# Convolution tap tables rebuilt as a three-part bf16 split stacked on partitions, with the expert loop's Vector work reordered

A Trainium2 kernel in raw Bass, reviewed for correctness before it was run.

## The reference

~~~python
import numpy as np
import jax
import jax.numpy as jnp
def _softmax(x, axis=-1):
    return jax.nn.softmax(x, axis=axis)
def _gelu(x):
    return jax.nn.gelu(x, approximate=True)
def _silu(x):
    return jax.nn.silu(x)
def _sigmoid(x):
    return jax.nn.sigmoid(x)
def _layernorm(x, axis=-1, eps=1e-05):
    m = jnp.mean(x, axis=axis, keepdims=True)
    v = jnp.var(x, axis=axis, keepdims=True)
    return (x - m) / jnp.sqrt(v + eps)
def _scatter_add(tgt, idx, src, axis=0):
    return tgt.at[idx].add(src)
def _segment_sum(src, seg, n):
    return jax.ops.segment_sum(src, seg, n)
kernel_name = 'mk_metaformer_d1_conv_nchw512_r2_cfd832'
def setup_inputs(seed: int=0):
    np.random.seed(seed)
    _w = jnp.asarray
    def _rec_inputs():
        import jax
        import jax.numpy as jnp
        _gk = jax.random.key(seed)
        x = -0.0001905 + 1 * jax.random.normal(jax.random.fold_in(_gk, 1), (128, 256, 9, 9), jnp.float32)
        return x
    x = _rec_inputs()
    def _L0_conv_setup():
        import jax, jax.numpy as jnp
        import numpy as np
        BS, C, H, W = (128, 256, 9, 9)
        D = 9
        SPA_HEAD = 32
        HW = H * W
        EPS = 1e-05
        def _bn(x, p, axis=1):
            g, b, m, v = p
            sh = [1] * x.ndim
            sh[axis] = -1
            return (x - m.reshape(sh)) * (g.reshape(sh) * jax.lax.rsqrt(v.reshape(sh) + EPS)) + b.reshape(sh)
        def _conv2d(x, w, groups=1):
            return jax.lax.conv_general_dilated(x, w, (1, 1), 'SAME', dimension_numbers=('NCHW', 'OIHW', 'NCHW'), feature_group_count=groups)
        key = jax.random.key(seed)
        ks = list(jax.random.split(key, 16))
        def rn(k, shape, s=0.05):
            return (jax.random.normal(k, shape) * s).astype(jnp.float32)
        def bnp(k, c):
            k1, k2, k3, k4 = jax.random.split(k, 4)
            g = jax.random.uniform(k1, (c,), minval=0.5, maxval=1.5)
            v = jax.random.uniform(k4, (c,), minval=0.5, maxval=1.5)
            return jnp.stack([g, rn(k2, (c,)), rn(k3, (c,)), v]).astype(jnp.float32)
        return {'x': jax.random.normal(ks[0], (BS, C, H, W), jnp.float32), 'alpha': jnp.full((1,), 0.5, jnp.float32), 'sa_key_w': rn(ks[1], (C, 1, 3, 3)), 'sa_key_bn': bnp(ks[2], C), 'sa_att_w1': rn(ks[3], (C, 2 * C // SPA_HEAD, 1, 1)), 'sa_att_bn': bnp(ks[4], C), 'sa_att_w2': rn(ks[5], (SPA_HEAD, C // SPA_HEAD, 1, 1)), 'sa_att_b2': rn(ks[6], (SPA_HEAD,)), 'se_key_w': rn(ks[7], (HW, 1, D)), 'se_key_b': rn(ks[8], (HW,)), 'se_att_w1': rn(ks[9], (HW, 2 * HW)), 'se_att_bn': bnp(ks[10], HW), 'se_att_w2': rn(ks[11], (D, HW)), 'se_att_b2': rn(ks[12], (D,)), 'se_val_w': rn(ks[13], (C, 1, 3, 3)), 'se_val_b': rn(ks[14], (C,))}
    _L0_conv_all = _L0_conv_setup()
    _L0_conv_in = {k: v for k, v in _L0_conv_all.items() if k in ('alpha', 'sa_key_w', 'sa_key_bn', 'sa_att_w1', 'sa_att_bn', 'sa_att_w2', 'sa_att_b2', 'se_key_w', 'se_key_b', 'se_att_w1', 'se_att_bn', 'se_att_w2', 'se_att_b2', 'se_val_w', 'se_val_b')}
    del _L0_conv_all
    def _L0_ffn_setup():
        import jax, jax.numpy as jnp
        import numpy as np
        B, S, D, H, E = (4, 1024, 256, 512, 8)
        key = jax.random.key(seed)
        ks = jax.random.split(key, 4)
        x = jax.random.normal(ks[0], (B, S, D), jnp.float32)
        Wr = jax.random.normal(ks[1], (E, D), jnp.float32) * 0.02
        br = jnp.zeros((E,), jnp.float32)
        W1 = jax.random.normal(ks[2], (E, D, H), jnp.float32) * 0.02
        b1 = jnp.zeros((E, H), jnp.float32)
        W2 = jax.random.normal(ks[3], (E, H, D), jnp.float32) * 0.02
        b2 = jnp.zeros((E, D), jnp.float32)
        return {'x': x, 'Wr': Wr, 'br': br, 'W1': W1, 'b1': b1, 'W2': W2, 'b2': b2}
    _L0_ffn_all = _L0_ffn_setup()
    _L0_ffn_in = {k: v for k, v in _L0_ffn_all.items() if k in ('Wr', 'br', 'W1', 'b1', 'W2', 'b2')}
    del _L0_ffn_all
    return {'x': x, 'L0_conv_alpha': _L0_conv_in['alpha'], 'L0_conv_sa_key_w': _L0_conv_in['sa_key_w'], 'L0_conv_sa_key_bn': _L0_conv_in['sa_key_bn'], 'L0_conv_sa_att_w1': _L0_conv_in['sa_att_w1'], 'L0_conv_sa_att_bn': _L0_conv_in['sa_att_bn'], 'L0_conv_sa_att_w2': _L0_conv_in['sa_att_w2'], 'L0_conv_sa_att_b2': _L0_conv_in['sa_att_b2'], 'L0_conv_se_key_w': _L0_conv_in['se_key_w'], 'L0_conv_se_key_b': _L0_conv_in['se_key_b'], 'L0_conv_se_att_w1': _L0_conv_in['se_att_w1'], 'L0_conv_se_att_bn': _L0_conv_in['se_att_bn'], 'L0_conv_se_att_w2': _L0_conv_in['se_att_w2'], 'L0_conv_se_att_b2': _L0_conv_in['se_att_b2'], 'L0_conv_se_val_w': _L0_conv_in['se_val_w'], 'L0_conv_se_val_b': _L0_conv_in['se_val_b'], 'L0_ffn_Wr': _L0_ffn_in['Wr'], 'L0_ffn_br': _L0_ffn_in['br'], 'L0_ffn_W1': _L0_ffn_in['W1'], 'L0_ffn_b1': _L0_ffn_in['b1'], 'L0_ffn_W2': _L0_ffn_in['W2'], 'L0_ffn_b2': _L0_ffn_in['b2']}
def reference(x, L0_conv_alpha, L0_conv_sa_key_w, L0_conv_sa_key_bn, L0_conv_sa_att_w1, L0_conv_sa_att_bn, L0_conv_sa_att_w2, L0_conv_sa_att_b2, L0_conv_se_key_w, L0_conv_se_key_b, L0_conv_se_att_w1, L0_conv_se_att_bn, L0_conv_se_att_w2, L0_conv_se_att_b2, L0_conv_se_val_w, L0_conv_se_val_b, L0_ffn_Wr, L0_ffn_br, L0_ffn_W1, L0_ffn_b1, L0_ffn_W2, L0_ffn_b2):
    import jax
    import jax.numpy as jnp
    def _L0_conv_ref(x, alpha, sa_key_w, sa_key_bn, sa_att_w1, sa_att_bn, sa_att_w2, sa_att_b2, se_key_w, se_key_b, se_att_w1, se_att_bn, se_att_w2, se_att_b2, se_val_w, se_val_b):
        import jax, jax.numpy as jnp
        import numpy as np
        BS, C, H, W = (128, 256, 9, 9)
        D = 9
        SPA_HEAD = 32
        HW = H * W
        EPS = 1e-05
        def _bn(x, p, axis=1):
            g, b, m, v = p
            sh = [1] * x.ndim
            sh[axis] = -1
            return (x - m.reshape(sh)) * (g.reshape(sh) * jax.lax.rsqrt(v.reshape(sh) + EPS)) + b.reshape(sh)
        def _conv2d(x, w, groups=1):
            return jax.lax.conv_general_dilated(x, w, (1, 1), 'SAME', dimension_numbers=('NCHW', 'OIHW', 'NCHW'), feature_group_count=groups)
        bs, c, h, w = x.shape
        hw = h * w
        k = x.reshape(bs, c, hw).transpose(0, 2, 1)
        k1 = jax.lax.conv_general_dilated(k, se_key_w, (1,), [(D // 2, D // 2)], dimension_numbers=('NCH', 'OIH', 'NCH'), feature_group_count=hw) + se_key_b[None, :, None]
        k1 = k1.transpose(0, 2, 1).reshape(bs, c, h, w)
        q_flat = x.reshape(bs, 1, c * hw)
        k_flat = k1.reshape(bs, 1, c * hw)
        kq = jnp.stack([q_flat, k_flat], axis=2).reshape(bs, 2 * hw, c)
        a = jax.nn.relu(_bn(jnp.einsum('oi,bic->boc', se_att_w1, kq), se_att_bn))
        a = jnp.einsum('oi,bic->boc', se_att_w2, a) + se_att_b2[None, :, None]
        a = jax.nn.softmax(a, axis=1)
        v = _conv2d(x, se_val_w, groups=c) + se_val_b[None, :, None, None]
        pad_v = jnp.pad(v, ((0, 0), (D // 2, D // 2), (0, 0), (0, 0)))
        v_win = jnp.stack([pad_v[:, k0:k0 + c] for k0 in range(D)], axis=2)
        out1 = jnp.einsum('bcdhw,bdc->bchw', v_win, a) + k1
        k1s = jax.nn.relu(_bn(_conv2d(x, sa_key_w, groups=c), sa_key_bn))
        kq2 = jnp.stack([k1s, x], axis=2).reshape(bs, 2 * c, h, w)
        a2 = jax.nn.relu(_bn(_conv2d(kq2, sa_att_w1, groups=SPA_HEAD), sa_att_bn))
        a2 = _conv2d(a2, sa_att_w2, groups=SPA_HEAD) + sa_att_b2[None, :, None, None]
        a2 = jax.nn.softmax(a2.reshape(bs, SPA_HEAD, hw), axis=-1)
        k2 = jnp.broadcast_to(a2[:, :, None, :], (bs, SPA_HEAD, c // SPA_HEAD, hw)).reshape(bs, c, hw)
        out2 = k1s + (k2 * x.reshape(bs, c, hw)).reshape(bs, c, h, w)
        return alpha * out1 + (1.0 - alpha) * out2
    def _L0_ffn_ref(x, Wr, br, W1, b1, W2, b2):
        import jax, jax.numpy as jnp
        import numpy as np
        B, S, D, H, E = (4, 1024, 256, 512, 8)
        b, s, d = x.shape
        n = b * s
        e = Wr.shape[0]
        xf = x.reshape(n, d)
        logits = xf @ Wr.T + br
        probs = jax.nn.softmax(logits, axis=-1)
        top2_prob, top2_idx = jax.lax.top_k(probs, 2)
        comb = jnp.zeros((n, e), x.dtype).at[jnp.arange(n)[:, None], top2_idx].add(top2_prob)
        h = jax.nn.gelu(jnp.einsum('nd,edh->enh', xf, W1) + b1[:, None, :], approximate=False)
        o = jnp.einsum('enh,ehd->end', h, W2) + b2[:, None, :]
        y = jnp.einsum('ne,end->nd', comb, o)
        return y.reshape(b, s, d)
    def _gn(v, G=32, eps=1e-05):
        B_, C_, H_, W_ = v.shape
        g = v.reshape(B_, G, C_ // G, H_, W_)
        m = jnp.mean(g, axis=(2, 3, 4), keepdims=True)
        s = jnp.var(g, axis=(2, 3, 4), keepdims=True)
        return ((g - m) / jnp.sqrt(s + eps)).reshape(v.shape)
    def _ln_c(v, eps=1e-06):
        m = jnp.mean(v, axis=1, keepdims=True)
        s = jnp.var(v, axis=1, keepdims=True)
        return (v - m) / jnp.sqrt(s + eps)
    def _ln_t(v, eps=1e-05):
        m = jnp.mean(v, axis=-1, keepdims=True)
        s = jnp.var(v, axis=-1, keepdims=True)
        return (v - m) / jnp.sqrt(s + eps)
    def _to_tokens(v):
        B_, C_, H_, W_ = v.shape
        return v.reshape(B_, C_, H_ * W_).transpose(0, 2, 1)
    def _from_tokens(t, like):
        B_, C_, H_, W_ = like.shape
        return t.transpose(0, 2, 1).reshape(B_, C_, H_, W_)
    x = x + _L0_conv_ref(_ln_c(x), L0_conv_alpha, L0_conv_sa_key_w, L0_conv_sa_key_bn, L0_conv_sa_att_w1, L0_conv_sa_att_bn, L0_conv_sa_att_w2, L0_conv_sa_att_b2, L0_conv_se_key_w, L0_conv_se_key_b, L0_conv_se_att_w1, L0_conv_se_att_bn, L0_conv_se_att_w2, L0_conv_se_att_b2, L0_conv_se_val_w, L0_conv_se_val_b)
    t = _to_tokens(x)
    t = t + _L0_ffn_ref(_ln_t(t), L0_ffn_Wr, L0_ffn_br, L0_ffn_W1, L0_ffn_b1, L0_ffn_W2, L0_ffn_b2)
    x = _from_tokens(t, x)
    return x
_drawn_inputs = setup_inputs
def setup_inputs(seed=0):
    import zlib
    import numpy as np
    out = dict(_drawn_inputs(seed))
    spreads = {'L0_ffn_br': (0.0, 0.346), 'L0_ffn_b1': (0.0, 0.8), 'L0_ffn_b2': (0.0, 0.314)}
    factors = {'L0_conv_sa_att_w1': 40.628,
     'L0_conv_sa_att_w2': 37.856,
     'L0_conv_sa_att_b2': 64.0,
     'L0_conv_se_att_w1': 8.0,
     'L0_conv_se_att_w2': 8.0,
     'L0_conv_se_att_b2': 45.282,
     'L0_conv_se_val_b': 6.583,
     'L0_ffn_W1': 2.829}
    for name, (base, spread) in spreads.items():
        noise = np.random.default_rng([zlib.crc32(name.encode()), seed]).standard_normal(out[name].shape)
        drawn = base * np.exp(spread * noise) if base else spread * noise
        out[name] = jnp.asarray(drawn.astype(out[name].dtype))
    for name, factor in factors.items():
        out[name] = (out[name] * factor).astype(out[name].dtype)
    return out
~~~

## The kernel before

This version passed the check below.

Parts that the change does not touch are left out, as marked.

~~~python
import concourse.bass as bass
from concourse import mybir
from contextlib import ExitStack
BS, C, H, W = 128, 256, 9, 9
HW = H * W
HALVES = C // 128
D = 9
EXPERTS, HID = 8, 512
BN_EPS, LN_C_EPS, LN_T_EPS = 1e-5, 1e-6, 1e-5
G = 4
GROUPS = BS // G
PAIRS = GROUPS // 2
TOK = G * HW
SUB = TOK // 3
KB = HID // 128
QUAD = 4
QUADS = C // QUAD
DEPTH = 4
CHUNK = 32
WSCALE = 64.0
SLOTS = 256
REGION = BS * HW + SLOTS
TILES = -(-(2 * BS * HW + EXPERTS * (SLOTS - 1)) // (2 * SLOTS)) * 2
BAND0, BAND1 = 132, 160
ZLEN = 264
BAND1_START = 96
CREDIT = 2
CREDITED = """k1_c k1_ev v_c ks_c pt_c e_c x1_c fin_c gel_c cv_p mb_p tr_c tq_p st_v0 st_v1 st_v2 st_v3 lg_p raw_p msk_c t_c band_p
              w2_p xft_c lgr_c rl_p sent0 sent1 yst0 yst1 yo_c back_p""".split()
def metaformer_kernel(nc, x, taps, tap_bn, tap_rows, toeplitz_mask, ident, band_masks, rot_masks, zstrings,
                      key_bias, se_w1, se_bn, se_w2, sa_w1, sa_bn, sa_w2, sa_b2, alpha, router, router_bias,
                      lower, before, region_start, turn, ffn_w1, ffn_b1, ffn_w2, ffn_b2, out):
    fp32, fp16 = mybir.dt.float32, mybir.dt.float16
    ALU, ACT, AX = mybir.AluOpType, mybir.ActivationFunctionType, mybir.AxisListType
    ctx = ExitStack()
    with ctx:
        def sb(name, shape, dt=fp32):
            return ctx.enter_context(nc.sbuf_tensor(name, shape, dt))
        def sem(name):
            return ctx.enter_context(nc.semaphore(name))
        def dram(name, shape):
            return nc.dram_tensor(name, shape, fp32, kind="Internal").ap()
        xn_d, k1_d, v_d, ks_d = (dram(n, [BS, C * HW]) for n in ("xn_d", "k1_d", "v_d", "ks_d"))
        rows_d = dram("rows_d", [EXPERTS * REGION + SLOTS, C])
        y_d = dram("y_d", [TILES * SLOTS, C])
        u_d = dram("u_d", [HW, 128, 136])
        ident_s = sb("ident_s", [128, 128])
        band_s = sb("band_s", [128, BAND0 + BAND1])
        rot_s = sb("rot_s", [128, 8])
        alpha_s = sb("alpha_s", [128, 2])
        se_w1_s = sb("se_w1_s", [HW, 2, HW])
        se_w2_s = sb("se_w2_s", [HW + 1, D])
        se_bn_s = sb("se_bn_s", [HW, 4])
        se_ab = sb("se_ab", [HW, 3])
        sa_w1_s = sb("sa_w1_s", [128, HALVES, 2, 128])
        sa_w2_s = sb("sa_w2_s", [128, HALVES, 128])
        sa_bn_s = sb("sa_bn_s", [128, HALVES, 4])
        sa_ab = sb("sa_ab", [128, HALVES, 3])
        sa_b2_s = sb("sa_b2_s", [128, HALVES])
        router_s = sb("router_s", [128, HALVES, EXPERTS])
        router_bias_s = sb("router_bias_s", [128, EXPERTS])
        lower_s = sb("lower_s", [128, EXPERTS * EXPERTS])
        b1_s = sb("b1_s", [128, EXPERTS * KB])
        before_s = sb("before_s", [128, 128])
        ones_s = sb("ones_s", [128, 128])
        region_s = sb("region_s", [128, EXPERTS])
        turn_s = sb("turn_s", [1, TILES])
        big = sb("big", [128, C * HW])
        pool_ = sb("pool_", [128, C * HW])
        cursor = [0]
        def take(parts, *dims):
            n = 1
            for d in dims:
                n *= d
            a = pool_[0:parts, cursor[0]:cursor[0] + n]
            cursor[0] += n
            assert cursor[0] <= C * HW
            names = "abcde"[:len(dims)]
            if len(dims) > 1:
                a = a.rearrange(f"p ({' '.join(names)}) -> p {' '.join(names)}",
                                **{m: d for m, d in zip(names, dims)})
            return a
        aux = sb("aux", [128, 4608])
        aux_at = [0]
        def take_aux(parts, *dims, dt=fp32):
            n = 1
            for d in dims:
                n *= d
            words = n if dt != fp16 else n // 2
            a = aux[0:parts, aux_at[0]:aux_at[0] + words]
            aux_at[0] += words
            assert aux_at[0] <= 4608
            a = a if dt == fp32 else a.bitcast(dt)
            names = "abcde"[:len(dims)]
            if len(dims) > 1:
                a = a.rearrange(f"p ({' '.join(names)}) -> p {' '.join(names)}",
                                **{m: d for m, d in zip(names, dims)})
            return a
        stats = take_aux(128, 4, HW)
        u_s = take_aux(128, 3, 136)
        xp_s = take_aux(128, 3, C)
        xt_s = take_aux(128, 3, C)
        kb_s = take_aux(128, HW)
        ps = ctx.enter_context(nc.psum_tensor("ps", [128, 8, 512], fp32))
        cursor[0] = 0
        mask_s = take(11, HW, HW + 1)
        m_s = take(HW + 1, CHUNK, 2, HW)
        taps_s = take(11, 2, C)
        tapc_s = take(11, 2, CHUNK)
        tapbn_s = take(11, 2, C)
        taprow_s = take(11, 2)
        xq_s = take(128, 2, QUAD, HW)
        pt_s = take(HW + 1, 2, QUAD, BS)
        v_s = take(128, DEPTH, QUAD, HW)
        ks_s = take(128, DEPTH, QUAD, HW)
        cursor[0] = 0
        kq_s = take(HW, 2, 2, G, C)
        xc_s, vc_s, kc_s, xr_s, kr_s = (take(128, 2, HALVES, G, HW) for _ in range(5))
        a_s = take(HW + 1, 2, G, C)
        lg_s = take(128, G * 4, D)
        st_s = take(128, 4, G * 4)
        ap_s = take(128, G * 4, 15)
        t1_s = take(128, G * 4, 32)
        ar_s = take(128, G * 4, 16)
        arx_s = take(128, G * 4, 128)
        a0_s = take(128, G, BAND0)
        a1_s = take(128, G, BAND1)
        a2_s = take(128, HALVES, TOK)
        e_s = take(128, 2, HALVES, G, HW)
        sm_s = take(128, 2, 4, HALVES * G)
        cursor[0] = 0
        w1_s = take(128, EXPERTS * 2 * HID).bitcast(fp16).rearrange("p (s n) -> p s n", s=2)
        w2_s = take(128, EXPERTS * KB * C).bitcast(fp16).rearrange("p (s n) -> p s n", s=2)
        b2_s = take(128, EXPERTS * C)
        rin_s = take(128, 2, 2, C)
        yo_s = take(128, 2, 2, C)
        stage_s = rin_s.rearrange("p a b c -> p a (b c)")
        i32, u32 = mybir.dt.int32, mybir.dt.uint32
        pos_s = sb("pos_s", [SUB, GROUPS * 6])
        wt_s = sb("wt_s", [SUB, GROUPS * 6])
        idx_s = sb("idx_s", [SUB, 2, 6], u32)
        base_s = sb("base_s", [SUB, EXPERTS])
        til_s = sb("til_s", [SUB, 4, EXPERTS])
# ... lines 144 to 160 left out
        aux_at[0] = 0
        xh_s = take_aux(128, 2, 2, HALVES * SLOTS, dt=fp16)
        hf_s = take_aux(128, KB * SLOTS)
        hh_s = take_aux(128, 2, 2, KB, SLOTS, dt=fp16)
        aux_at[0] = 0
        got_s = take_aux(SUB, 2, 6, C)
        mix_s = take_aux(SUB, 3, C)
        names = """tapc_c settle_g settle_v settle_p var_c root_c win_out w_in x_in norm xn_out k1_out u_in xp_c
                   tr_c xt_c k1_c k1_ev tab_in tab_c xq_c rk_in0 rk_in1 mb_p mb_e0 mb_e1 tq_p pt_c cv_p
                   v_c ks_c r1_c st_v0 st_v1 st_v2 st_v3 ch_d ch_g kq_in0 kq_in1 c_in0 c_in1 v_in0 v_in1 t_c se1_p a_c lg_p lgs_c ex_c ar_c
# ... lines 171 to 174 left out
        S = {n: sem(n) for n in names}
        def by_pixel(buf):
            return buf[:, :].rearrange("b (c p) -> b p c", p=HW)
        def by_channel(buf):
            return buf[:, :].rearrange("b (c p) -> b c p", p=HW)
        chan = 8
        W_IN = 16 * 19
        block = ctx.enter_context(nc.Block())
        @block.sync
        def _(sp):
            sp.dma_start(big[:, :], x).then_inc(S["x_in"], 16)
            n = 0
            for dst, src in ((ident_s[:, :], ident), (band_s[:, :], band_masks), (rot_s[:, :], rot_masks),
                             (alpha_s[:, 0:1], alpha), (se_w1_s[:, :, :], se_w1), (se_w2_s[:, :], se_w2),
                             (se_bn_s[:, :], se_bn), (sa_w1_s[:, :, :, :], sa_w1), (sa_w2_s[:, :, :], sa_w2),
                             (sa_bn_s[:, :, :], sa_bn), (sa_b2_s[:, :], sa_b2), (router_s[:, :, :], router),
                             (router_bias_s[:, :], router_bias), (lower_s[:, :], lower), (b1_s[:, :], ffn_b1),
                             (before_s[:, :], before),
                             (region_s[:, :], region_start), (turn_s[:, :], turn), (kb_s[:, :], key_bias)):
                sp.dma_start(dst, src).then_inc(S["w_in"], 16)
                n += 1
            assert 16 * n == W_IN
            sp.wait_ge(S["norm"], 1)
            sp.dma_start(xn_d, big[:, :]).then_inc(S["xn_out"], 16)
            window = bass.AP(zstrings.tensor, 127, [[ZLEN, HW], [-1, 128], [1, 136]])
            sp.dma_start(u_d, window).then_inc(S["win_out"], 16)
            sp.wait_ge(S["win_out"], 16)
            with sp.Fori(0, HW // 3) as i:
                sp.wait_ge(S["k1_c"], i + CREDIT)
                src = u_d[bass.ds(i * 3, 3), :, :].rearrange("t c j -> c t j")
                sp.dma_start(u_s[:, :, :], src).then_inc(S["u_in"], 16)
            sp.wait_ge(S["k1_ev"], HW // 3 + CREDIT)
            sp.dma_start(k1_d, pool_[:, :]).then_inc(S["k1_out"], 16)
            sp.wait_ge(S["k1_out"], 16)
            sp.wait_ge(S["xn_out"], 16)
            for dst, src in ((mask_s, toeplitz_mask), (taps_s, taps), (tapbn_s, tap_bn), (taprow_s, tap_rows)):
                sp.dma_start(dst, src).then_inc(S["tab_in"], 16)
            with sp.Fori(0, QUADS // DEPTH) as i:
                for k in range(DEPTH):
                    q = i * DEPTH + k
                    cols = bass.ds(q * (QUAD * HW), QUAD * HW)
                    for dst, src, made in ((v_d, v_s, "v_c"), (ks_d, ks_s, "ks_c")):
                        sp.wait_ge(S[made], q + 1 + CREDIT)
                        sp.dma_start(dst[:, cols].rearrange("b (c p) -> b c p", p=HW),
                                     src[:, k]).then_inc(S[f"st_v{k}"], 16)
            for k in range(DEPTH):
                sp.wait_ge(S[f"st_v{k}"], 32 * (QUADS // DEPTH) + CREDIT)
            def load_pair(i, first=False):
                for par in range(2):
                    g = i * 2 + par
                    rows = bass.ds(g * G, G)
                    if not first:
                        sp.wait_ge(S["se1_p"], 2 * g - 2)
                    for k, src in enumerate((xn_d, k1_d)):
                        sp.dma_start(kq_s[:, par, k],
                                     src[rows, :].rearrange("b (i j) -> i b j", j=C)).then_inc(S[f"kq_in{par}"], 16)
                    if not first:
                        sp.wait_ge(S["t_c"], g - 1 + CREDIT)
                    for dst, src, come in ((kc_s, ks_d, "c_in"), (xc_s, xn_d, "c_in"), (kr_s, k1_d, "rk_in"),
                                           (xr_s, x, "rk_in")):
                        for h in range(HALVES):
                            sp.dma_start(dst[:, par, h],
                                         src[rows, h * 128 * HW:(h + 1) * 128 * HW]
                                         .rearrange("b (c p) -> c b p", p=HW)).then_inc(S[f"{come}{par}"], 16)
            load_pair(0, first=True)
            with sp.Fori(1, PAIRS) as i:
                load_pair(i)
            sp.wait_ge(S["x1_c"], GROUPS + CREDIT)
            sp.dma_start(b2_s, bass.AP(ffn_b2.tensor, 0, [[0, 128], [1, EXPERTS * C]])).then_inc(S["b2_in"], 16)
            for n in range(EXPERTS * 4):
                e, second, k = n // 4, (n // 2) % 2, n % 2
                if n >= 2:
                    sp.wait_ge(S["wlo_c"], n - 1)
                sp.dma_start(stage_s[:, n % 2], (ffn_w2 if second else ffn_w1)[e, k]).then_inc(S[f"wst_in{n % 2}"], 16)
            sp.wait_ge(S["base_c"], 1)
            for e in range(EXPERTS):
# ... lines 251 to 291 left out
        def _(pe):
# ... lines 293 to 311 left out
            def turn_quad(q, par):
# ... lines 313 to 317 left out
                last.then_inc(S["tq_p"], 1)
            per_chunk = CHUNK // QUAD
            with pe.Fori(0, C // CHUNK) as i:
                turn_quad(i * per_chunk, 0)
                pe.wait_ge(S["ks_c"], i * per_chunk + CREDIT)
                pe.wait_ge(S["tapc_c"], i + 1)
                for n in range(9):
                    if n >= 2:
# ... lines 326 to 328 left out
                    for m in range(9):
                        last = nc.tensor.matmul(flat[:, m * 2 * CHUNK:(m + 1) * 2 * CHUNK].rearrange("p (v c) -> p v c", v=2),
                                                mask_s[:, n * 9 + m, :],
                                                tapc_s[:, :, :],
                                                start=True, stop=True)
                    last.then_inc(S["mb_p"], 1)
                for k in range(per_chunk):
# ... lines 336 to 342 left out
                    if k >= 2:
                        pe.wait_ge(S["ks_c"], q - 1 + CREDIT)
                    b0 = 6 if par == 0 else 2
                    for c in range(QUAD):
                        o = ps[:, b0 + c // 2, (c % 2) * 2 * HW:(c % 2 + 1) * 2 * HW]
# ... lines 348 to 523 left out
        def _(dve):
            done = {"before": 0, "links": 0, "roots": 0}
            def link(ins):
                done["links"] += 1
                ins.then_inc(S["ch_d"], 1)
                dve.wait_ge(S["ch_d"], done["before"] + done["links"])
            def inverse_root(var, eps, scale, dst):
                nc.vector.tensor_scalar(dst, var, scale, eps, ALU.mult, ALU.add).then_inc(S["var_c"], 1)
                done["roots"] += 1
                dve.wait_ge(S["root_c"], done["roots"])
                link(nc.vector.reciprocal(dst, dst))
            dve.wait_ge(S["w_in"], W_IN)
            for p, ab in ((se_bn_s[:, :].unsqueeze(1), se_ab[:, :].unsqueeze(1)), (sa_bn_s, sa_ab)):
                gg, bb, mm, vv = (p[:, :, k:k + 1] for k in range(4))
                inverse_root(vv, BN_EPS, 1.0, ab[:, :, 0:1])
                link(nc.vector.tensor_tensor(ab[:, :, 0:1], ab[:, :, 0:1], gg, ALU.mult))
                link(nc.vector.tensor_tensor(ab[:, :, 2:3], ab[:, :, 0:1], mm, ALU.mult))
                link(nc.vector.tensor_tensor(ab[:, :, 1:2], bb, ab[:, :, 2:3], ALU.subtract))
            link(nc.vector.tensor_scalar(alpha_s[:, 1:2], alpha_s[:, 0:1], -1.0, 1.0, ALU.mult, ALU.add))
            dve.wait_ge(S["x_in"], 16)
            link(nc.vector.reduce_sum(stats[:, 0, :], by_pixel(big), axis=AX.X))
            link(nc.vector.tensor_scalar(stats[:, 0, :], stats[:, 0, :], 1.0 / C, None, ALU.mult))
            link(nc.vector.tensor_tensor(by_channel(big), by_channel(big),
                                         stats[:, 0, :].unsqueeze(1).to_broadcast([128, C, HW]), ALU.subtract))
            link(nc.vector.tensor_tensor(by_channel(pool_), by_channel(big), by_channel(big), ALU.mult))
            link(nc.vector.reduce_sum(stats[:, 1, :], by_pixel(pool_), axis=AX.X))
            inverse_root(stats[:, 1, :], LN_C_EPS, 1.0 / C, stats[:, 1, :])
            nc.vector.tensor_tensor(by_channel(big), by_channel(big),
                                    stats[:, 1, :].unsqueeze(1).to_broadcast([128, C, HW]),
                                    ALU.mult).then_inc(S["norm"], 1)
            with dve.Fori(0, HW // 3) as i:
                dve.wait_ge(S["k1_c"], i + 1 + CREDIT)
                nc.vector.tensor_tensor(by_pixel(pool_)[:, bass.ds(i * 3, 3), :], ps[:, 3:6, 0:C],
                                        kb_s[:, bass.ds(i * 3, 3)].unsqueeze(2).to_broadcast([128, 3, C]),
                                        ALU.add).then_inc(S["k1_ev"], 1)
            dve.wait_ge(S["tab_in"], 64)
            inverse_root(tapbn_s[:, 1, :], BN_EPS, 1.0, tapbn_s[:, 1, :])
            link(nc.vector.tensor_tensor(tapbn_s[:, 0, :], tapbn_s[:, 0, :], tapbn_s[:, 1, :], ALU.mult))
            link(nc.vector.tensor_scalar(tapbn_s[:, 0, :], tapbn_s[:, 0, :], taprow_s[:, 0:1], taprow_s[:, 1:2],
                                         ALU.mult, ALU.add))
            link(nc.vector.tensor_tensor(taps_s[:, 1, :], taps_s[:, 1, :], tapbn_s[:, 0, :], ALU.mult))
            nc.vector.memset(pt_s[:, :, :, :], 1.0).then_inc(S["tab_c"], 1)
            with dve.Fori(0, C // CHUNK) as i:
                dve.wait_ge(S["mb_p"], i * 9 + CREDIT)
                nc.vector.tensor_copy(tapc_s[:, :, :], taps_s[:, :, bass.ds(i * CHUNK, CHUNK)]).then_inc(S["tapc_c"], 1)
                for n in range(1, 9, 2):
                    dve.wait_ge(S["mb_p"], i * 9 + n + 1 + CREDIT)
                    if n == 1:
                        dve.wait_ge(S["cv_p"], i * 8 + CREDIT)
                    flat = ps[0:HW + 1, 2:4, :].rearrange("p b n -> p (b n)")[:, 0:9 * 2 * CHUNK]
                    nc.vector.tensor_copy(m_s[:, :, :, n * 9:(n + 1) * 9].rearrange("p c v m -> p m v c"),
                                          flat.rearrange("p (m v c) -> p m v c", m=9, v=2)).then_inc(S["mb_e1"], 1)
                for k in range(CHUNK // QUAD):
                    q, par = i * (CHUNK // QUAD) + k, k % 2
                    dve.wait_ge(S["tq_p"], q + 1 + CREDIT)
                    dve.wait_ge(S["cv_p"], q - 1 + CREDIT)
                    nc.vector.tensor_copy(pt_s[0:HW, par, :, :].rearrange("p c b -> p (c b)"),
                                          ps[0:HW, 4 + par, :]).then_inc(S["pt_c"], 1)
            for k in range(DEPTH):
                dve.wait_ge(S[f"st_v{k}"], 32 * (QUADS // DEPTH) + CREDIT)
            link(nc.vector.memset(a_s[:, :, :], 1.0))
            link(nc.vector.memset(ap_s[:, :, :], 0.0))
            nc.vector.memset(t1_s[:, :, :], 0.0).then_inc(S["phase_a"], 1)
            dve.wait_ge(S["phase_a"], 1)
            def pixel_maximum(g, par):
                for h in range(HALVES):
                    dve.wait_ge(S["l2_p"], g * 2 + h + 1)
                    ins = nc.vector.reduce_max(sm_s[:, par, 0, h * G:(h + 1) * G],
                                               ps[:, 2 + h, 0:TOK].rearrange("p (b n) -> p b n", b=G), axis=AX.X)
                link(ins)
                bb = sa_b2_s[:, :].unsqueeze(2).to_broadcast([128, HALVES, G])
                m3 = sm_s[:, par].rearrange("p k (h b) -> p k h b", h=HALVES)
                link(nc.vector.tensor_tensor(m3[:, 1], m3[:, 0], bb, ALU.add))
                nc.vector.tensor_tensor(m3[:, 2], bb, m3[:, 1], ALU.subtract).then_inc(S["l2m_c"], 1)
            def mask_bands(g):
                for n in range(2):
                    dve.wait_ge(S["raw_p"], g * 2 + n + 1 + CREDIT)
                    raw = ps[:, 5 - n, :].rearrange("p (b c) -> p b c", b=2)
                    nc.vector.tensor_tensor(a0_s[:, 2 * n:2 * n + 2, :], raw[:, :, 0:BAND0],
# ... lines 603 to 625 left out
            def tap_softmax(i):
# ... lines 627 to 630 left out
                nc.vector.tensor_tensor(lg_s, lg, st_s[:, 0, :].unsqueeze(2).to_broadcast(wide),
                                        ALU.subtract).then_inc(S["lgs_c"], 1)
                dve.wait_ge(S["ex_c"], i + 1)
                link(nc.vector.reduce_sum(st_s[:, 1, :], lg_s, axis=AX.X))
# ... lines 635 to 638 left out
                for r in range(4):
                    a = ap_s[:, :, 3 - r:15 - r]
                    if r == 0:
                        link(nc.vector.tensor_scalar(t1_s[:, :, 0:12], a, rot_s[:, 0:1], None, ALU.mult))
                    else:
                        link(nc.vector.scalar_tensor_tensor(t1_s[:, :, 0:12], a, rot_s[:, r:r + 1], t1_s[:, :, 0:12],
                                                            ALU.mult, ALU.add))
                link(nc.vector.tensor_copy(t1_s[:, :, 16:28], t1_s[:, :, 0:12]))
                link(nc.vector.tensor_scalar(ar_s, t1_s[:, :, 0:16], rot_s[:, 4:5], None, ALU.mult))
                for r in range(1, 4):
                    ins = nc.vector.scalar_tensor_tensor(ar_s, t1_s[:, :, 16 - 4 * r:32 - 4 * r], rot_s[:, 4 + r:5 + r],
                                                         ar_s, ALU.mult, ALU.add)
                    if r < 3:
                        link(ins)
                    else:
                        ins.then_inc(S["ar_c"], 1)
            def dve_turn(i, front=True, back=True):
# ... lines 656 to 678 left out
            for n in range(EXPERTS * 4):
                e, second, k = n // 4, (n // 2) % 2, n % 2
                w = w2_s if second else w1_s
                cols = slice((2 * e + k) * 512, (2 * e + k + 1) * 512)
                st = stage_s[:, n % 2]
# ... lines 684 to 686 left out
                nc.vector.scalar_tensor_tensor(w[:, 1, cols], st, WSCALE, w[:, 0, cols],
                                               ALU.mult, ALU.subtract).then_inc(S["wlo_c"], 1)
            nc.vector.memset(ones_s[:, :], 1.0).then_inc(S["ones_v"], 1)
            dve.wait_ge(S["rm_p"], 1)
# ... lines 691 to 698 left out
            with dve.Fori(0, GROUPS // 2) as i:
                done["before"], done["links"] = i * (2 * per_r) + base, 0
                for par in range(2):
# ... lines 702 to 728 left out
                    nc.vector.tensor_tensor(pr_s[:, :, 1, :], pr_s[:, :, 0, :], m1.to_broadcast([SUB, 3, EXPERTS]),
                                            ALU.subtract).then_inc(S["probs_c"], 1)
                    dve.wait_ge(S["ex2_c"], g + 1)
                    link(nc.vector.reduce_sum(m1.rearrange("p s o -> p (s o)"), pr_s[:, :, 2, :], axis=AX.X))
# ... lines 733 to 776 left out
            nc.vector.tensor_copy(tili_s[:, 1, :], base_s[:, :])
            link(nc.vector.tensor_tensor(cnt, base_s[:, :], region_s[0:SUB, :], ALU.subtract))
            link(nc.vector.tensor_scalar(cnt, cnt, float(SLOTS - 1), None, ALU.add))
            link(nc.vector.tensor_copy(tili_s[:, 0, :], cnt))
# ... lines 781 to 784 left out
            for e in range(1, EXPERTS):
                link(nc.vector.tensor_tensor(ends[:, e:e + 1], ends[:, e:e + 1], ends[:, e - 1:e], ALU.add))
            link(nc.vector.tensor_tensor(delta, ends, tiles, ALU.subtract))
            link(nc.vector.scalar_tensor_tensor(delta, delta, float(SLOTS), region_s[0:SUB, :], ALU.mult, ALU.subtract))
            link(nc.vector.tensor_tensor(cnt[:, 1:EXPERTS], delta[:, 1:EXPERTS], delta[:, 0:EXPERTS - 1], ALU.subtract))
            full = [1, TILES, EXPERTS]
            link(nc.vector.tensor_tensor(tcmp_s[:, 0], ends[0:1, :].unsqueeze(1).to_broadcast(full),
# ... lines 792 to 795 left out
            nc.vector.tensor_scalar(tab_s[:, 2, :], tab_s[:, 0, :], float(EXPERTS), float(SLOTS), ALU.is_lt, ALU.mult)
            link(nc.vector.tensor_tensor(tab_s[:, 1, :], turn_s[:, :], tab_s[:, 1, :], ALU.subtract))
            link(nc.vector.tensor_tensor(tab_s[:, 1, :], tab_s[:, 1, :], tab_s[:, 2, :], ALU.mult))
            link(nc.vector.scalar_tensor_tensor(tab_s[:, 2, :], tab_s[:, 0, :], float(REGION), tab_s[:, 1, :],
                                                ALU.mult, ALU.add))
            link(nc.vector.tensor_scalar(tab_s[:, 3, :], tab_s[:, 0, :], float(EXPERTS - 1), None, ALU.min))
            link(nc.vector.tensor_copy(tabi_s[:, 0, :], tab_s[:, 2, :]))
            nc.vector.tensor_copy(tabi_s[:, 1, :], tab_s[:, 3, :]).then_inc(S["base_c"], 1)
            pos, new, other = pos_s[:, :], step_s[:, 0, :], step_s[:, 1, :]
            link(nc.vector.tensor_scalar(new, pos, delta[:, 0:1], None, ALU.add))
            for e in range(1, EXPERTS):
                link(nc.vector.tensor_scalar(other, pos, float(e * REGION), cnt[:, e:e + 1], ALU.is_ge, ALU.mult))
                link(nc.vector.tensor_tensor(new, new, other, ALU.add))
            link(nc.vector.tensor_copy(pos, new))
            dve.wait_ge(S["pad_out"], 16 * (EXPERTS + 1))
            dve.wait_ge(S["b2_in"], 16)
            dve.sem_inc(S["tab_r"], 1)
            def split_rows(t, par):
                dve.wait_ge(S["xhi_c"], t + 1)
                nc.vector.tensor_tensor(xh_s[:, par, 1, :], ps[:, par, :], xh_s[:, par, 0, :],
                                        ALU.subtract).then_inc(S["xlo_c"], 1)
            def split_hidden(t, par):
                dve.wait_ge(S["gel_c"], 4 * (t + 1) + CREDIT)
                hi, lo = (hh_s[:, par, k].rearrange("p j n -> p (j n)") for k in range(2))
                nc.vector.tensor_copy(hi, hf_s).then_inc(S["hhi_c"], 1)
                dve.wait_ge(S["hhi_c"], t + 1)
                nc.vector.tensor_tensor(lo, hf_s, hi, ALU.subtract).then_inc(S["hlo_c"], 1)
            def scaled_rows(t, par, k):
                e = dve.value_load(tabi_s[0:1, 1, bass.ds(t, 1)], min_val=0, max_val=EXPERTS - 1)
                dve.wait_ge(S["w2_p"], t + 1 + CREDIT)
                dve.wait_ge(S[f"yst{par}"], 16 * k + CREDIT)
                nc.vector.scalar_tensor_tensor(yo_s[:, par], ps[:, 6 + par, :].rearrange("p (s c) -> p s c", s=2),
                                               1.0 / WSCALE, b2_s[:, bass.ds(e * C, C)].unsqueeze(1)
                                               .to_broadcast([128, 2, C]), ALU.mult, ALU.add).then_inc(S["yo_c"], 1)
            split_rows(0, 0)
            split_rows(1, 1)
            with dve.Fori(0, TILES // 2 - 1) as i:
                for k in range(2):
                    t = i * 2 + 1 + k
                    dve.wait_ge(S["h_p"], 4 * t)
                    split_rows(t + 1, k)
                    split_hidden(t - 1, k)
                    scaled_rows(t - 1, k, i)
            for t in range(TILES - 2, TILES):
                split_hidden(t, t % 2)
                scaled_rows(t, t % 2, t // 2)
            def ask(g, par):
                dve.sem_inc(S["settle_v"], 1)
                nc.vector.tensor_copy(idx_s[:, par, :], pos_s[:, bass.ds(g * 6, 6)]).then_inc(S["idx2_c"], 1)
            def combine(g, par, come):
                dve.wait_ge(S[f"gat{par}"], 96 * come)
                dve.wait_ge(S["back_p"], g + CREDIT)
                dve.sem_inc(S["settle_v"], 1)
                w0, w1 = (wt_s[:, bass.ds(g * 6 + 3 * k, 3)].unsqueeze(2).to_broadcast([SUB, 3, C]) for k in range(2))
                nc.vector.tensor_tensor(mix_s[:, :, :], got_s[:, par, 0:3, :], w0, ALU.mult).then_inc(S["mx0_c"], 1)
                nc.vector.tensor_tensor(got_s[:, par, 3:6, :], got_s[:, par, 3:6, :], w1, ALU.mult).then_inc(S["mx0_c"], 1)
                dve.wait_ge(S["mx0_c"], 2 * g + 2)
                nc.vector.tensor_tensor(mix_s[:, :, :], mix_s[:, :, :], got_s[:, par, 3:6, :],
                                        ALU.add).then_inc(S["mix_c"], 1)
                dve.wait_ge(S["mix_c"], g + 1)
            def finish(g):
                x1 = big[:, bass.ds(g * (HALVES * TOK), HALVES * TOK)].rearrange("p (h t) -> p h t", h=HALVES)
                dve.wait_ge(S["back_p"], g + 1 + CREDIT)
                nc.vector.tensor_tensor(x1, x1, ps[:, 0:2, 0:TOK], ALU.add).then_inc(S["fin_c"], 1)
            ask(0, 0)
            ask(1, 1)
            with dve.Fori(0, GROUPS // 2 - 1) as i:
                for par in range(2):
                    combine(i * 2 + par, par, i + 1)
                    ask(i * 2 + par + 2, par)
                    finish(i * 2 + par)
            for g in range(GROUPS - 2, GROUPS):
                combine(g, g % 2, g // 2 + 1)
                finish(g)
        @block.scalar
        def _(act):
# ... lines 872 to 881 left out
            act.wait_ge(S["var_c"], 4)
            nc.scalar.activation(tapbn_s[:, 1, :], tapbn_s[:, 1, :], ACT.Sqrt).then_inc(S["root_c"], 1)
            act.wait_ge(S["tab_c"], 1)
            with act.Fori(0, C // CHUNK) as i:
                for n in range(0, 9, 2):
                    act.wait_ge(S["mb_p"], i * 9 + n + 1 + CREDIT)
                    if n == 0:
                        act.wait_ge(S["cv_p"], i * 8 + CREDIT)
                    flat = ps[0:HW + 1, 0:2, :].rearrange("p b n -> p (b n)")[:, 0:9 * 2 * CHUNK]
                    nc.scalar.activation(m_s[:, :, :, n * 9:(n + 1) * 9].rearrange("p c v m -> p m v c"),
                                         flat.rearrange("p (m v c) -> p m v c", m=9, v=2), ACT.Copy).then_inc(S["mb_e0"], 1)
                for k in range(CHUNK // QUAD):
                    q, par = i * (CHUNK // QUAD) + k, k % DEPTH
                    b0 = 6 if k % 2 == 0 else 2
                    act.wait_ge(S["cv_p"], q + 1 + CREDIT)
                    act.wait_ge(S[f"st_v{par}"], 32 * (i * (CHUNK // QUAD // DEPTH) + k // DEPTH) + CREDIT)
                    cv = ps[:, b0:b0 + 2, 0:4 * HW].rearrange("p k (c v n) -> p k c v n", c=2, v=2)
                    nc.scalar.activation(v_s[:, par].rearrange("p (k c) n -> p k c n", k=2), cv[:, :, :, 0, :],
# ... lines 900 to 1008 left out
                    pool.wait_ge(S["xft_c"], g + 1 + CREDIT)
                    pool.wait_ge(S["idx_c"], g + 1)
                    settle()
                    for k in range(6):
                        nc.gpsimd.indirect_dma_start(
                            out=rows_d[:, :], out_offset=bass.IndirectOffsetOnAxis(ap=idx_s[:, par, k:k + 1], axis=0),
                            in_=xf_s[:, par, k % 3, :], in_offset=None).then_inc(S[f"scat{par}"], 16)
                for par in range(2):
                    pool.wait_ge(S[f"scat{par}"], 96 * (i + 1))
                    pool.sem_inc(S[f"sent{par}"], 1)
            for par in range(2):
                pool.wait_ge(S[f"yst{par}"], 16 * (TILES // 2) + CREDIT)
            pool.wait_ge(S["w2_p"], TILES + CREDIT)
            with pool.Fori(0, GROUPS // 2) as i:
                for par in range(2):
                    g = i * 2 + par
                    pool.wait_ge(S["idx2_c"], g + 1)
                    settle()
                    for k in range(6):
                        nc.gpsimd.indirect_dma_start(
                            out=got_s[:, par, k, :], out_offset=None, in_=y_d[:, :],
                            in_offset=bass.IndirectOffsetOnAxis(ap=idx_s[:, par, k:k + 1], axis=0))\
                          .then_inc(S[f"gat{par}"], 16)
def _shape_constants(np):
    toep = np.zeros((11, HW, HW + 1), np.float32)
    for ky in range(3):
        for kx in range(3):
            for y in range(H):
                for xx in range(W):
                    yy, xi = y + ky - 1, xx + kx - 1
                    if 0 <= yy < H and 0 <= xi < W:
                        toep[ky * 3 + kx, y * W + xx, yy * W + xi] = 1.0
    toep[9, :, HW] = -1.0
    toep[10, :, HW] = 1.0
    r = np.arange(128)
    band0 = (abs(np.arange(BAND0)[None] - r[:, None]) <= D // 2)
    band1 = (abs(np.arange(BAND1)[None] + BAND1_START - 128 - r[:, None]) <= D // 2)
    turn = (r - D // 2) % 16
    rot = np.concatenate([(turn % 4)[:, None] == np.arange(4), (turn // 4)[:, None] == np.arange(4)], 1)
    rows = np.ones((11, 2), np.float32)
    rows[:, 1] = 0.0
    rows[10] = (0.0, 1.0)
    before = (r[:, None] < r[None]).astype(np.float32)
    region = np.tile(np.arange(EXPERTS, dtype=np.float32) * REGION, (128, 1))
    tiles = np.arange(TILES, dtype=np.float32)[None]
    lower = np.tile(np.tril(np.ones((EXPERTS, EXPERTS)), -1).reshape(1, -1), (128, 1))
    f = np.float32
    return toep, np.concatenate([band0, band1], 1).astype(f), rot.astype(f), rows, lower.astype(f), before, region, tiles
def kernel(**inputs):
    import numpy as np
    import concourse.bacc as bacc
    from concourse import mybir as mb
    from concourse.bass_utils import run_bass_kernel_spmd
    i = {k.replace("L0_", ""): np.ascontiguousarray(v) for k, v in inputs.items()}
    toep, bands, rot, rows, lower, before, region, tiles = _shape_constants(np)
    f = np.float32
    taps = np.zeros((11, 2, C), f)
    taps[0:9, 0] = i["conv_se_val_w"].reshape(C, 9).T
    taps[10, 0] = i["conv_se_val_b"]
    taps[0:9, 1] = i["conv_sa_key_w"].reshape(C, 9).T
    taps[9, 1] = i["conv_sa_key_bn"][2]
    taps[10, 1] = i["conv_sa_key_bn"][1]
    tap_bn = np.ascontiguousarray(np.broadcast_to(i["conv_sa_key_bn"][[0, 3]], (11, 2, C)))
    z = np.zeros((HW, ZLEN), f)
    z[:, 127:136] = i["conv_se_key_w"][:, 0, ::-1]
    w1 = i["conv_sa_att_w1"].reshape(C, 8, 2)
    w2 = i["conv_sa_att_w2"].reshape(C // 8, 8)
    sa_w1 = np.zeros((128, HALVES, 2, 128), f)
    sa_w2 = np.zeros((128, HALVES, 128), f)
    for h in range(HALVES):
        for g in range(16):
# ... lines 1080 to 1086 left out
    arrays = {
        "x": i["x"].reshape(BS, C * HW), "taps": taps, "tap_bn": tap_bn, "tap_rows": rows, "toeplitz_mask": toep,
        "ident": np.eye(128, dtype=f), "band_masks": bands, "rot_masks": rot, "zstrings": z,
        "key_bias": np.broadcast_to(i["conv_se_key_b"], (128, HW)),
# ... lines 1091 to 1103 left out
    for name, a in arrays.items():
        a = np.ascontiguousarray(a)
        feeds[f"in_{name}"] = a
        args.append(nc.dram_tensor(f"in_{name}", a.shape, mb.dt.from_np(a.dtype), kind="ExternalInput").ap())
    args.append(nc.dram_tensor("out_0", (BS, C * HW), mb.dt.float32, kind="ExternalOutput").ap())
# ... lines 1109 to 1112 left out
~~~

## The change

The matmuls that build the depthwise-convolution matrices move from fp32 to bf16 without losing precision. Each fp32 tap is split into three bf16 parts held on partitions 0–10, 32–42 and 64–74, and a 0/±1 mask repeated on the same rows lets one matmul with a contraction of 75 add the parts in fp32. The unused rows between the blocks are zeroed, and the mask arrives from the host as bf16 bit patterns. In the expert loop the hidden activations are split before the next tile's rows, so that the second matmul can start earlier.

~~~diff
--- before.py
+++ after.py
@@ -16,8 +16,9 @@
 QUAD = 4
 QUADS = C // QUAD
 DEPTH = 4
 CHUNK = 32
+TAP_ROWS = 64 + 11
 WSCALE = 64.0
 SLOTS = 256
 REGION = BS * HW + SLOTS
 TILES = -(-(2 * BS * HW + EXPERTS * (SLOTS - 1)) // (2 * SLOTS)) * 2
@@ -29,9 +30,9 @@
               w2_p xft_c lgr_c rl_p sent0 sent1 yst0 yst1 yo_c back_p""".split()
 def metaformer_kernel(nc, x, taps, tap_bn, tap_rows, toeplitz_mask, ident, band_masks, rot_masks, zstrings,
                       key_bias, se_w1, se_bn, se_w2, sa_w1, sa_bn, sa_w2, sa_b2, alpha, router, router_bias,
                       lower, before, region_start, turn, ffn_w1, ffn_b1, ffn_w2, ffn_b2, out):
-    fp32, fp16 = mybir.dt.float32, mybir.dt.float16
+    fp32, fp16, bf16 = mybir.dt.float32, mybir.dt.float16, mybir.dt.bfloat16
     ALU, ACT, AX = mybir.AluOpType, mybir.ActivationFunctionType, mybir.AxisListType
     ctx = ExitStack()
     with ctx:
         def sb(name, shape, dt=fp32):
@@ -102,12 +103,14 @@
         xt_s = take_aux(128, 3, C)
         kb_s = take_aux(128, HW)
         ps = ctx.enter_context(nc.psum_tensor("ps", [128, 8, 512], fp32))
         cursor[0] = 0
-        mask_s = take(11, HW, HW + 1)
+        mask_s = take(TAP_ROWS, HW * (HW + 1) // 2).bitcast(bf16).rearrange("p (m n) -> p m n", n=HW + 1)
         m_s = take(HW + 1, CHUNK, 2, HW)
         taps_s = take(11, 2, C)
-        tapc_s = take(11, 2, CHUNK)
+        tapr_s = take(11, 2, C)
+        taph_s = take(TAP_ROWS, C).bitcast(bf16).rearrange("p (v c) -> p v c", v=2)
+        tapc_s = take(TAP_ROWS, CHUNK).bitcast(bf16).rearrange("p (v c) -> p v c", v=2)
         tapbn_s = take(11, 2, C)
         taprow_s = take(11, 2)
         xq_s = take(128, 2, QUAD, HW)
         pt_s = take(HW + 1, 2, QUAD, BS)
@@ -206,9 +209,9 @@
             sp.wait_ge(S["k1_ev"], HW // 3 + CREDIT)
             sp.dma_start(k1_d, pool_[:, :]).then_inc(S["k1_out"], 16)
             sp.wait_ge(S["k1_out"], 16)
             sp.wait_ge(S["xn_out"], 16)
-            for dst, src in ((mask_s, toeplitz_mask), (taps_s, taps), (tapbn_s, tap_bn), (taprow_s, tap_rows)):
+            for dst, src in ((mask_s.bitcast(mybir.dt.uint16), toeplitz_mask), (taps_s, taps), (tapbn_s, tap_bn), (taprow_s, tap_rows)):
                 sp.dma_start(dst, src).then_inc(S["tab_in"], 16)
             with sp.Fori(0, QUADS // DEPTH) as i:
                 for k in range(DEPTH):
                     q = i * DEPTH + k
@@ -555,18 +558,25 @@
                 dve.wait_ge(S["k1_c"], i + 1 + CREDIT)
                 nc.vector.tensor_tensor(by_pixel(pool_)[:, bass.ds(i * 3, 3), :], ps[:, 3:6, 0:C],
                                         kb_s[:, bass.ds(i * 3, 3)].unsqueeze(2).to_broadcast([128, 3, C]),
                                         ALU.add).then_inc(S["k1_ev"], 1)
+            link(nc.vector.memset(taph_s, 0.0))
             dve.wait_ge(S["tab_in"], 64)
             inverse_root(tapbn_s[:, 1, :], BN_EPS, 1.0, tapbn_s[:, 1, :])
             link(nc.vector.tensor_tensor(tapbn_s[:, 0, :], tapbn_s[:, 0, :], tapbn_s[:, 1, :], ALU.mult))
             link(nc.vector.tensor_scalar(tapbn_s[:, 0, :], tapbn_s[:, 0, :], taprow_s[:, 0:1], taprow_s[:, 1:2],
                                          ALU.mult, ALU.add))
             link(nc.vector.tensor_tensor(taps_s[:, 1, :], taps_s[:, 1, :], tapbn_s[:, 0, :], ALU.mult))
+            for k in range(3):
+                part = taph_s[32 * k:32 * k + 11]
+                left = taps_s if k == 0 else tapr_s
+                link(nc.vector.tensor_copy(part, left))
+                if k < 2:
+                    link(nc.vector.tensor_tensor(tapr_s, left, part, ALU.subtract))
             nc.vector.memset(pt_s[:, :, :, :], 1.0).then_inc(S["tab_c"], 1)
             with dve.Fori(0, C // CHUNK) as i:
                 dve.wait_ge(S["mb_p"], i * 9 + CREDIT)
-                nc.vector.tensor_copy(tapc_s[:, :, :], taps_s[:, :, bass.ds(i * CHUNK, CHUNK)]).then_inc(S["tapc_c"], 1)
+                nc.vector.tensor_copy(tapc_s[:, :, :], taph_s[:, :, bass.ds(i * CHUNK, CHUNK)]).then_inc(S["tapc_c"], 1)
                 for n in range(1, 9, 2):
                     dve.wait_ge(S["mb_p"], i * 9 + n + 1 + CREDIT)
                     if n == 1:
                         dve.wait_ge(S["cv_p"], i * 8 + CREDIT)
@@ -831,11 +841,11 @@
             split_rows(1, 1)
             with dve.Fori(0, TILES // 2 - 1) as i:
                 for k in range(2):
                     t = i * 2 + 1 + k
+                    split_hidden(t - 1, k)
                     dve.wait_ge(S["h_p"], 4 * t)
                     split_rows(t + 1, k)
-                    split_hidden(t - 1, k)
                     scaled_rows(t - 1, k, i)
             for t in range(TILES - 2, TILES):
                 split_hidden(t, t % 2)
                 scaled_rows(t, t % 2, t // 2)
@@ -1039,8 +1049,12 @@
                     if 0 <= yy < H and 0 <= xi < W:
                         toep[ky * 3 + kx, y * W + xx, yy * W + xi] = 1.0
     toep[9, :, HW] = -1.0
     toep[10, :, HW] = 1.0
+    toep3 = np.zeros((TAP_ROWS, HW, HW + 1), np.float32)
+    for part in range(3):
+        toep3[32 * part:32 * part + 11] = toep
+    toep = (toep3.view(np.uint32) >> 16).astype(np.uint16)
     r = np.arange(128)
     band0 = (abs(np.arange(BAND0)[None] - r[:, None]) <= D // 2)
     band1 = (abs(np.arange(BAND1)[None] + BAND1_START - 128 - r[:, None]) <= D // 2)
     turn = (r - D // 2) % 16
~~~

## The check

The check is the build for the chip, then a run in the instruction-level simulator with its race detector on. The run must end, and the outputs must be finite and agree with the reference within bounds. The ways it can end:

A. it passes
B. a data race: two accesses to the same memory (SBUF, PSUM or DRAM) that nothing orders, a PSUM bank conflict among them
C. a semaphore race: a wait that different increments can meet, or an increment or clear that is not ordered with a wait and can change what the wait sees
D. deadlock or hang: instructions wait on each other for ever, whether the build finds the cycle, the simulator stops, or the run times out
E. NaN or inf turns up in an output or on the way
F. wrong values: finite, but they differ from the reference by more than the check allows
G. a read of memory that was never written or still holds another tile's data, or an access out of bounds
H. the build refuses the kernel: no space, an operand or instruction that the hardware rules do not allow, or a check of the builder such as low-precision accumulation
I. the chip stops the program with an error

## The review, before the run

**Reuse of `pool_` (least trusted).** `taph_s` is carved out of `pool_`. With the cursor at 0, `mask_s` takes 3321 words, `m_s` 5184, `taps_s` 512 and `tapr_s` 512. `taph_s` therefore occupies words 9529–9784 of partitions 0–74.

Just before this phase, `pool_` holds all of k1. The loop ending in `.then_inc(S["k1_ev"], 1)` fills it. SP then waits for `k1_ev` and issues `sp.dma_start(k1_d, pool_[:, :]).then_inc(S["k1_out"], 16)`, which reads every column.

In the old code, DVE's next write into `pool_` came after `dve.wait_ge(S["tab_in"], 64)`. SP issues the table loads only after `sp.wait_ge(S["k1_out"], 16)`, so `tab_in` ordered DVE behind the store.

The new `link(nc.vector.memset(taph_s, 0.0))` stands before that wait. DVE reaches it straight after its last `k1_ev` increment, the same event that releases the DMA. `link` orders DVE only against itself through `ch_d`, and no visible DVE line waits on `k1_out`.

The DMA read and the memset write overlap with no ordering. The store moves 128 × 20736 × 4 bytes, about 10.6 MB, which takes tens of microseconds. The memset covers 512 bf16 elements per partition, roughly half a microsecond. Channels 117–120 of k1 for batches 0–74 could reach `k1_d` as zeros. The race detector should report this before any comparison of values.

**Operand partitions.** At k = 1, `tensor_tensor(tapr_s, left, part, ALU.subtract)` reads `tapr_s` from partition 0 and `taph_s[32:43]` from partition 32. The Trainium skill's VectorE page says that the compiler back end refuses a `tensor_tensor` whose SBUF inputs start on different partitions, and that such an instruction can hang with a later one that does not wait for it. `link` supplies the wait, so the hang is closed. If the build includes the back end's verifier, this line is refused before simulation. That is the main rival outcome.

**Space and views.** The phase's total is 14595 words against 20736. 3321 words give 6642 bf16 values, which is 81 × 82. 256 words give 2 × 256 and 32 words give 2 × 32. Starts are whole words. Safe.

**Mask load.** The host keeps the upper 16 bits of ±1 and 0, which are exact in bf16. Source and destination are both uint16, so no cast is asked of the SP queue. All 75 rows are written. Safe.

**Uninitialised rows.** Rows 11–31 and 43–63 are zero in both `taph_s` and `mask_s`. The copy into `tapc_s` covers all 75 rows, so no NaN enters the contraction.

**Numerics.** Three bf16 parts carry about 24 significant bits. The mask products are exact and the matmul adds in fp32, so precision is close to the old path.

**Semaphores.** `tab_in` still receives four DMAs, 64 in all. `ch_d` gains six links, each counted by `done["links"]`. Later bases come from lines not shown and presumably use the same counter. `tapc_c`, `mb_p` and `tab_c` counts are unchanged. PE reads the mask only after `tapc_c`, which follows `tab_in` on DVE.

**Next phase over the same memory.** The `st_v` waits imply that the convolutions have finished, and so that the last reads of mask, taps and `m_s` have too. Safe.

**Expert loop reorder.** `split_hidden(t - 1, k)` waits for `gel_c` at 4t + CREDIT, which needs tile t − 1's first matmuls. Their rows were split in an earlier trip or before the loop, so no cycle appears. `dve.wait_ge(S["h_p"], 4 * t)` still precedes the overwrite of `xh_s`. The previous `scaled_rows` wait on `w2_p` still protects `hh_s`. A consumer in the omitted lines that relied on the old order remains a small risk.

Chances: A 3%, B 63%, C 1%, D 2%, E 1%, F 3%, G 1%, H 25%, I 1%.

Forecast: B.

## The result

The version failed with a data race.

~~~text
RaceCondition: Single-core race (core 0)
WRITE(pool_) without proper synchronization with prior op WRITE(pool_) which is DVE instruction #46, but this WRITE is only synchronized with DVE instructions through #45.
Prior Instruction I-2199 : DVE TensorTensor out=[dt.float32@pool__set:R[DVE_tmp_2210][[20736, 128], [1, 3], [81, 256]]] in=[dt.float32@ps_set+1536:[[4096, 128], [512, 3], [1, 256]], dt.float32@aux_set:R[DVE_tmp_2206][[4608, 128], [1, 3], [0, 256]]] op=AluOpType.add  update:S[k1_ev]++1
Current Instruction I-2214 : DVE Memset out=[dt.uint32@pool__set+9529:[[20736, 75], [1, 256]]] mode=Const constant=0  update:S[ch_d]++1
~~~

## The repair

A later version passed the same check. Against the failing version:

~~~diff
--- before.py
+++ after.py
@@ -553,20 +553,20 @@
             inverse_root(stats[:, 1, :], LN_C_EPS, 1.0 / C, stats[:, 1, :])
             nc.vector.tensor_tensor(by_channel(big), by_channel(big),
                                     stats[:, 1, :].unsqueeze(1).to_broadcast([128, C, HW]),
                                     ALU.mult).then_inc(S["norm"], 1)
             with dve.Fori(0, HW // 3) as i:
                 dve.wait_ge(S["k1_c"], i + 1 + CREDIT)
                 nc.vector.tensor_tensor(by_pixel(pool_)[:, bass.ds(i * 3, 3), :], ps[:, 3:6, 0:C],
                                         kb_s[:, bass.ds(i * 3, 3)].unsqueeze(2).to_broadcast([128, 3, C]),
                                         ALU.add).then_inc(S["k1_ev"], 1)
+            dve.wait_ge(S["tab_in"], 64)
             link(nc.vector.memset(taph_s, 0.0))
-            dve.wait_ge(S["tab_in"], 64)
             inverse_root(tapbn_s[:, 1, :], BN_EPS, 1.0, tapbn_s[:, 1, :])
             link(nc.vector.tensor_tensor(tapbn_s[:, 0, :], tapbn_s[:, 0, :], tapbn_s[:, 1, :], ALU.mult))
             link(nc.vector.tensor_scalar(tapbn_s[:, 0, :], tapbn_s[:, 0, :], taprow_s[:, 0:1], taprow_s[:, 1:2],
                                          ALU.mult, ALU.add))
             link(nc.vector.tensor_tensor(taps_s[:, 1, :], taps_s[:, 1, :], tapbn_s[:, 0, :], ALU.mult))
             for k in range(3):
                 part = taph_s[32 * k:32 * k + 11]
                 left = taps_s if k == 0 else tapr_s
                 link(nc.vector.tensor_copy(part, left))
~~~

## Why

**The fault.** The change placed `link(nc.vector.memset(taph_s, 0.0))` between the k1 loop and `dve.wait_ge(S["tab_in"], 64)`. `taph_s` is a slice of `pool_`, and at that moment `pool_` still holds k1.

**The reported pair.** DVE instructions ahead of the memset can be counted from the code:
- the two parameter sets give 2 × 5 = 10;
- the alpha line gives 1;
- the channel norm gives 8;
- the loop `with dve.Fori(0, HW // 3) as i:` gives 27.

That is 19 + 27 = 46. Instruction #46 is therefore the loop's last trip, i = 26, and #45 is the trip before it.

The last trip writes pixels 78 to 80 of every channel, at words 81c + 78 to 81c + 80. The message puts the memset at word 9529 with 256 words on 75 partitions. The two share words 9555–9557, 9636–9638 and 9717–9719, which belong to channels 117 to 119.

The last trip signals only `k1_ev`, and nothing shown makes DVE wait for that increment before the memset. `link` waits on `ch_d`, and only after its own instruction has been issued, so it cannot order the memset behind earlier work. DVE is known to be past #45 probably because its last `k1_c` wait depends on PE having waited for the previous `k1_ev`. Those PE lines are left out, so this step is inferred.

**A second unordered pair.** SP runs `sp.dma_start(k1_d, pool_[:, :])` once `k1_ev` reaches its full count. That DMA reads the words the memset clears. In the failing version DVE waits on neither `k1_out` nor `tab_in` before the memset. The message names only the first pair, so no run shows this one being reported.

**The repair.** It moves `dve.wait_ge(S["tab_in"], 64)` above the memset. The order is now:
1. the last `k1_ev` increment;
2. SP's `sp.wait_ge(S["k1_ev"], HW // 3 + CREDIT)`;
3. the k1 store;
4. `sp.wait_ge(S["k1_out"], 16)`;
5. four table DMAs, 16 each;
6. `tab_in` at 64;
7. the memset.

Both pairs are ordered by real events, so this is a cure and does not merely satisfy the checker. A DVE wait on `k1_ev` alone would have covered the reported pair and left the store exposed (not run).

**What is unrelated.** The repair is that one move. The bf16 split, the stacked mask, the uint16 load, the subtract whose inputs start on partitions 0 and 32, and the reordered `split_hidden` all remain in the version that passed.

**Not settled.** No run shows whether the checker would have reported the store pair next, or what values the failing version would have produced.

## On a chip

Yes, very probably: by the code the memset can clear words 9529 to 9784 (parts of channels 117 and 120, all of 118 and 119) of k1 for batches 0 to 74 before the 10.6 MB store has read them, and the Trainium skill's "DMA: Bandwidth & Descriptors" page puts such a transfer at tens of microseconds, against well under one for the memset. For the reported write-after-write pair nothing shown measures the chip; the VectorE page reports stale reads between unsynchronised Vector instructions but no misordered pair of writes, so harm from that pair alone is open. None of this was run on a chip.

## The review in hindsight

The forecast was right, and so was the place: the review worked out words 9529–9784, which match the message's offset, and saw that the memset stands before the `tab_in` wait that used to guard `pool_`.

It chose a different pair from the one reported. It named the k1 store against the memset; the tool named DVE's own last k1 write. The step "`link` orders DVE only against itself through `ch_d`" is true of what follows a linked instruction; the gap is that the review did not ask whether DVE's own last k1 write was ordered before the memset. `link` waits after its instruction, and the last loop trip increments `k1_ev` rather than `ch_d`, so nothing holds the memset behind that write. Asking which wait covers the last `k1_ev` would have shown it.

The 25% on a refused build rested on the subtract whose inputs start on different partitions. The passing version keeps that line, so this check accepts it.

## What to carry to other kernels

When a new write is added to a buffer carved out of shared memory, find the wait that released that memory to the next phase and put the write below it. Check the previous phase's last write by the same engine as well as readers on other engines, since program order did not count as order here. A helper that waits after its instruction orders later work on that engine behind that instruction; it does not order that instruction behind what came before. Prefer a wait that transitively covers every earlier user, as `tab_in` does here for the last k1 write and the store, to one that covers only the pair the tool happened to name.
